# A change to a kernel

A Trainium2 kernel in raw Bass for eight cores. Each change is traced through the code before it is run; then its result is given, and at the end why.

## The inputs

From the reference program:

~~~python
kernel_name = 'mk_seq_preln_d1_jaxref_1024_8031fb'
def setup_inputs(seed: int = 0):
    np.random.seed(seed)
    _w = jnp.asarray
    def _L0_attn_setup():
        import jax, jax.numpy as jnp
        import numpy as np
        import math
        D_MODEL = 1024
        N_HEADS = 16
        DECAY_SCALE = 0.25
        def power_law_mask(n, decay_scale):
            i = jnp.arange(n)[:, None]
            j = jnp.arange(n)[None, :]
            delta = (i - j).astype(jnp.float32)
            decay = jnp.where(delta > 0, -decay_scale * jnp.log(jnp.maximum(delta, 1.0)), 0.0)
            return jnp.where(j > i, -jnp.inf, decay)
        key = jax.random.key(seed)
        ks = jax.random.split(key, 9)
        B, N, D = (2, 2048, D_MODEL)
        s = 1.0 / math.sqrt(D)
        return {'x': jax.random.normal(ks[0], (B, N, D), dtype=jnp.float32), 'Wq': jax.random.normal(ks[1], (D, D), dtype=jnp.float32) * s, 'bq': jnp.zeros((D,), dtype=jnp.float32), 'Wk': jax.random.normal(ks[2], (D, D), dtype=jnp.float32) * s, 'bk': jnp.zeros((D,), dtype=jnp.float32), 'Wv': jax.random.normal(ks[3], (D, D), dtype=jnp.float32) * s, 'bv': jnp.zeros((D,), dtype=jnp.float32), 'Wo': jax.random.normal(ks[4], (D, D), dtype=jnp.float32) * s, 'bo': jnp.zeros((D,), dtype=jnp.float32)}
    _L0_attn_in = _L0_attn_setup()
    def _L0_ffn_setup():
        import jax, jax.numpy as jnp
        import numpy as np
        OUT_FEATURES = 512
        IN_FEATURES = 512
        def _unfold_tt(G1, G2):
            W = jnp.einsum('abcd,cefg->abefdg', G1, G2)
            return W.reshape(OUT_FEATURES, IN_FEATURES)
        key = jax.random.key(seed)
        ks = jax.random.split(key, 5)
        std = np.sqrt(2.0 / IN_FEATURES).astype(np.float32)
        x = jax.random.normal(ks[0], (8, 4096, 2 * IN_FEATURES), dtype=jnp.float32)
        G1_R = jax.random.uniform(ks[1], (1, 32, 4, 32), jnp.float32, -std, std)
        G2_R = jax.random.uniform(ks[2], (4, 16, 1, 16), jnp.float32, -std, std)
        G1_I = jax.random.uniform(ks[3], (1, 32, 4, 32), jnp.float32, -std, std)
        G2_I = jax.random.uniform(ks[4], (4, 16, 1, 16), jnp.float32, -std, std)
        bias_real = jnp.zeros((OUT_FEATURES,), jnp.float32)
        bias_imag = jnp.zeros((OUT_FEATURES,), jnp.float32)
        return {'x': x, 'G1_R': G1_R, 'G2_R': G2_R, 'G1_I': G1_I, 'G2_I': G2_I, 'bias_real': bias_real, 'bias_imag': bias_imag}
    _L0_ffn_in = _L0_ffn_setup()
    _d = {
        "L0_attn_x": _L0_attn_in["x"],
        "L0_attn_Wq": _L0_attn_in["Wq"],
        "L0_attn_bq": _L0_attn_in["bq"],
        "L0_attn_Wk": _L0_attn_in["Wk"],
        "L0_attn_bk": _L0_attn_in["bk"],
        "L0_attn_Wv": _L0_attn_in["Wv"],
        "L0_attn_bv": _L0_attn_in["bv"],
        "L0_attn_Wo": _L0_attn_in["Wo"],
        "L0_attn_bo": _L0_attn_in["bo"],
        "L0_ffn_G1_R": _L0_ffn_in["G1_R"],
        "L0_ffn_G2_R": _L0_ffn_in["G2_R"],
        "L0_ffn_G1_I": _L0_ffn_in["G1_I"],
        "L0_ffn_G2_I": _L0_ffn_in["G2_I"],
        "L0_ffn_bias_real": _L0_ffn_in["bias_real"],
        "L0_ffn_bias_imag": _L0_ffn_in["bias_imag"],
    }
    _x0 = _d["L0_attn_x"]
    _d["L0_attn_x"] = jax.random.normal(jax.random.fold_in(jax.random.key(seed), 1), (8, 2048, 1024), dtype=_x0.dtype)
    del _x0
    return _d
~~~

## The kernel

This version passes the check below. Parts that the changes do not touch are left out, as marked.

~~~python
import numpy as np
import ml_dtypes
import math
from contextlib import ExitStack
import concourse.bass as bass
import concourse.mybir as mybir
from concourse.bass_utils import run_bass_kernel_spmd
F32 = mybir.dt.float32
BF16 = mybir.dt.bfloat16
AF = mybir.ActivationFunctionType
ALU = mybir.AluOpType
AX = mybir.AxisListType
SEQ, D, H, DK = 2048, 1024, 16, 64
NT = SEQ // 128
FT = D // 128
PAIRS = FT
NCH = SEQ // 512
DEC_W = 2432
QR = 10
STEPS = [(c, p, mt) for c in range(NCH) for p in range(PAIRS) for mt in range(4 * c + 4)]
# ... lines 21 to 41 stand in the diff
        plan.append({"st": list(steps), "fill": list(fill), "av": list(av), "dve": [], "act": [], "done": []})
        return plan[-1]
# ... lines 44 to 85 stand in the diff
            while at < len(passes) and (acc + passes[at][2] / 2 <= goal or j == n - 1):
                lab, k, w = passes[at]
                if fill and fill[-1][0] == lab:
                    fill[-1] = (lab, fill[-1][1], k + 1)
                else:
# ... lines 91 to 127 stand in the diff
                s["dve"].insert(0, ("BN", lab[1]))
    return plan
# ... lines 130 to 136 stand in the diff
        EVICT_AT[_lab] = _n + 1
_NORM = {lab[1]: e for e, s in enumerate(PLAN) for lab in s["dve"] if lab[0] == "A"}
# ... lines 139 to 141 left out
def build_program():
    nc = bass.Bass("TRN2", target_bir_lowering=False, dynamic_dma_scratch_size=8192)
    dx = nc.dram_tensor("x", [SEQ, D], F32, kind="ExternalInput").ap()
    dwq = nc.dram_tensor("wq", [D, D], F32, kind="ExternalInput").ap()
# ... lines 146 to 162 stand in the diff
        def sem(name):
# ... lines 164 to 181 stand in the diff
            if at is None:
                at = (top[0] + 31) // 32 * 32
                top[0] = at + size
            return nc.alloc_sbuf_tensor_at(name, [parts, cols], dt, offset=at), at
        KT, _ = place("KT", PAIRS * SEQ, BF16)
        V, at_v = place("V", NT * D, BF16)
        attnT, at_attn = place("attnT", NCH * PAIRS * 512, BF16)
        Wk, at_wk = place("Wk", FT * D, BF16)
        Wq, at_wq = place("Wq", FT * D, BF16)
        Wv, at_wv = place("Wv", FT * D, BF16)
        Wf, _ = place("Wf", FT * D, BF16)
        QT, _ = place("QT", QR * 512, BF16)
        xnT, at_xnT = place("xnT", FT * 512, BF16)
        PT, _ = place("PT", 4 * 1024, BF16)
# ... lines 196 to 216 stand in the diff
        B1, _ = place("B1", DEC_W, F32, at=at_v)
        B2, _ = place("B2", DEC_W, F32, at=at_v + 4 * DEC_W)
        xfirst, _ = place("xfirst", 4 * 1024, F32, at=at_attn)
# ... lines 220 to 232 stand in the diff
        pr = E(nc.psum_tensor("pr", [128, 512], F32))
        gp = [E(nc.psum_tensor(f"gp{j}", [128, 512], F32)) for j in range(2)]
        xnTv = xnT[:, :].rearrange("p (a n) -> p a n", a=FT)
        xn2Tv = xn2T[:, :].rearrange("p (s a n) -> p s a n", s=2, a=FT)
        def bank(lab):
            return gp[GROUP_AT[lab] % 2]
        def evicted(lab):
            return (s_eva if lab in ON_ACT else s_evd), EVICT_AT[lab]
        def x_tile(n):
            if n < 4:
# ... lines 243 to 248 stand in the diff
            return ((c * PAIRS + p) % QR) * 512
        def trim(c, mt):
# ... lines 251 to 254 left out
        def st_tile(g, no):
            return stP[g % 2][:, :].rearrange("p (h n) -> p h n", h=2)[:, :, no:512]
# ... lines 257 to 297 stand in the diff
                    s.dma_start(out=dout[t * 128:(t + 1) * 128, :],
                                in_=outb[:, (t % 2) * 1024:(t % 2 + 1) * 1024]).then_inc(s_out[t % 2], 16)
            s.wait_ge(s_out[0], 16 * NT // 2)
# ... lines 301 to 332 stand in the diff
                tmp3 = wtmp[:, :].rearrange("p (b e) -> p b e", b=32)
                if n == 0:
                    g.wait_ge(s_g, 32)
                else:
                    g.wait_ge(s_wfp, n)
                if k < 7:
                    r = (k + 1) // 2
                    if k == 0 or k % 2 == 1:
                        o1 = t * 256 + part * 128 + r * 32
                        o2 = t * 128 + part * 64 + r * 16
                        ins = g.tensor_mul(acc3 if k == 0 else tmp3,
                                           g1s[:, o1:o1 + 32].unsqueeze(2).to_broadcast([128, 32, 16]),
                                           g2s[:, o2:o2 + 16].unsqueeze(1).to_broadcast([128, 32, 16]))
                    else:
                        ins = g.tensor_add(wacc[:, :], wacc[:, :], wtmp[:, :])
                elif k == 7:
                    o = t * D + part * 512
                    ins = g.tensor_copy(Wf[:, o:o + 512], wacc[:, :])
                else:
                    o = (4 + t) * D + (1 - part) * 512
                    if part == 0:
                        ins = g.tensor_copy(Wf[:, o:o + 512], wacc[:, :])
# ... lines 355 to 390 stand in the diff
                o = (n % 4) * 16
                if n < NT:
                    src, got, val = x_tile(n)
                    v.wait_ge(got, val)
                else:
                    src = x2_tile(n - NT)
                    v.wait_ge(*evicted(("O", n - NT, 1)))
                v.bn_stats(stat[:, o:o + 6], src[:, 0:512]).then_inc(s_bn, 1)
                v.bn_stats(stat[:, o + 6:o + 12], src[:, 512:1024]).then_inc(s_bn, 1)
                v.wait_ge(s_bn, 2 * n + 2)
                v.bn_aggr(stat[:, o + 12:o + 14], stat[:, o:o + 12]).then_inc(s_stat, 1)
            def norm_apply(n):
                o = (n % 4) * 16
                src = x_tile(n)[0] if n < NT else x2_tile(n - NT)
                v.wait_ge(s_rstd, n + 1)
                if n >= 2:
                    v.wait_ge(s_grp, GROUP_AT[("T", n - 2)] + 1)
                v.tensor_scalar(xnrot[:, (n % 2) * 1024:(n % 2 + 1) * 1024], src, stat[:, o + 12:o + 13],
# ... lines 409 to 415 stand in the diff
                else:
                    v.wait_ge(s_mln, 1)
                    v.scalar_tensor_tensor(B1[:, :], B1[:, :], -0.25, B2[:, :], ALU.mult,
                                           ALU.add).then_inc(s_mask, 1)
            def evict(lab):
                what, ps = lab[0], bank(lab)
                v.wait_ge(s_grp, GROUP_AT[lab] + 1)
                if what == "T":
# ... lines 424 to 426 left out
                    else:
                        if n >= NT + 2:
                            v.wait_ge(s_grp, GROUP_AT[("F", n - NT - 2, 1)] + 1)
                        dst = xn2Tv[:, n % 2]
                    v.tensor_copy(dst, ps[:, :].bitcast(BF16).rearrange("p (a n) -> p a n", a=FT)
                                  ).then_inc(s_evd, 1)
                elif what == "V":
# ... lines 434 to 468 stand in the diff
                v.scalar_tensor_tensor(negc[:, c * 8:(c + 1) * 8], bexp[:, 0:8], -1.0, bexp[:, 8:16],
                                       ALU.mult, ALU.subtract).then_inc(s_negc, 1)
# ... lines 471 to 480 left out
            def normalise(n):
                if n == 2 * PAIRS:
                    v.wait_ge(s_wfp, 72)
                v.wait_ge(s_rc, n + 1)
                v.tensor_mul(attnT[:, n * 512:(n + 1) * 512], pv[:, :], recip[:, :]).then_inc(s_attn, 1)
            v.memset(cst[:, 0:1], 1e-5).then_inc(s_const, 1)
            v.memset(cst[:, 1:2], math.log(0.5)).then_inc(s_const, 1)
# ... lines 488 to 496 stand in the diff
                    if lab not in ON_ACT:
                        evict(lab)
                for g in s["av"]:
# ... lines 500 to 522 stand in the diff
                o = (n % 4) * 16
                a.wait_ge(s_stat, n + 1)
                if n == 0:
                    a.wait_ge(s_const, 4)
                a.activation(stat[:, o + 15:o + 16], stat[:, o + 13:o + 14], AF.Ln,
                             bias=cst[:, 0:1]).then_inc(s_rln, 1)
# ... lines 529 to 531 left out
            def mask(k):
                if k == 1:
                    a.wait_ge(s_mask, 1)
                    a.activation(B1[:, :], B1[:, :], AF.Ln).then_inc(s_mln, 1)
                else:
                    a.wait_ge(s_mask, 2)
                    a.activation(decay[:, :], B1[:, :], AF.Exp).then_inc(s_mdec, 1)
            def evict(lab):
                what, ps = lab[0], bank(lab)
                a.wait_ge(s_grp, GROUP_AT[lab] + 1)
# ... lines 542 to 550 stand in the diff
                        a.wait_ge(s_const, 5)
                    n = c * PAIRS + p - QR
# ... lines 553 to 556 left out
                    a.activation(QT[:, o:o + 512], ps[:, :], AF.Identity, bias=bq8[:, p:p + 1],
                                 scale=0.125).then_inc(s_eva, 1)
                elif what == "B":
                    c = lab[1]
                    if c >= 1:
                        a.wait_ge(s_negc, c)
# ... lines 563 to 576 stand in the diff
                if p == 0 and mt == 0:
                    a.wait_ge(s_negc, c + 1)
                a.wait_ge(s_st, g + 1)
# ... lines 580 to 586 stand in the diff
                    a.wait_ge(s_attn, n)
                a.activation(recip[:, :], pr[:, :], AF.Ln).then_inc(s_rl, 1)
# ... lines 589 to 608 left out
        def _(t):
            def group(lab, k0, k1):
                what, ps, u = lab[0], bank(lab), GROUP_AT[lab]
                if k0 == 0 and u >= 2:
                    t.wait_ge(*evicted(GROUPS[u - 2]))
                if what == "T":
                    n = lab[1]
                    o = (n % 2) * 1024
                    if k0 == 0:
                        t.wait_ge(s_xn, n + 1)
                        if n == 0:
# ... lines 620 to 632 stand in the diff
                                       start=(k == 0), stop=(k == FT - 1))
                elif what == "V":
                    i, half = lab[1], lab[2]
                    if k0 == 0:
                        t.wait_ge(*evicted(("T", i)))
                        if i == 0:
                            t.wait_ge(s_w["wv_" + "ab"[half]], 16)
                    j = i % 4
                    for k in range(k0, k1):
                        ins = t.matmul(ps[:, :], xnTv[:, k, j * 128:(j + 1) * 128],
# ... lines 643 to 675 stand in the diff
                                       Wo[:, k * D + ch * 512:k * D + (ch + 1) * 512],
                                       start=(k == 0), stop=(k == FT - 1))
                elif what == "F":
                    i, ch = lab[1], lab[2]
                    if k0 == 0 and ch == 0:
                        t.wait_ge(*evicted(("T", NT + i)))
                        if i == 0:
                            t.wait_ge(s_wfp, 72)
# ... lines 684 to 737 left out
def kernel(L0_attn_x, L0_attn_Wq, L0_attn_bq, L0_attn_Wk, L0_attn_bk,
# ... lines 739 to 741 left out
    x = np.ascontiguousarray(np.asarray(L0_attn_x, dtype=np.float32))
    wq = np.ascontiguousarray(np.asarray(L0_attn_Wq, dtype=np.float32))
# ... lines 744 to 752 stand in the diff
        np.asarray(L0_ffn_bias_imag, dtype=np.float32)]).reshape(1, D))
    def rows1(G):
        X = np.asarray(G, dtype=np.float32)[0].transpose(2, 1, 0)
        return np.broadcast_to(X[:, None], (32, 16, 4, 32)).reshape(512, 128)
    def rows2(G):
        Y = np.asarray(G, dtype=np.float32)[:, :, 0, :].transpose(2, 0, 1)
# ... lines 759 to 779 stand in the diff
    return out
~~~

## The check

Each version is built for the chip and then run in the instruction-level simulator with its race detector on. The run must end, and the outputs must be finite and agree with the reference within bounds. A version can fail by a data race, a semaphore race, a deadlock, NaN or inf, wrong values, a read of memory that it has not written, or a refusal by the build. The simulator fills memory that was never written with NaN and refuses most reads of bytes that still belong to an earlier tile. The race detector takes semaphore waits and drains, with what follows from them, as order. Queue order serves between TensorE's matmuls and transposes, except in the row-tile case below; on another engine it does not order a compute instruction's write after an earlier compute instruction's read, whatever the distance. It also counts as data races, when nothing orders them, two engines on one PSUM bank and 32-partition quadrant, reads included; two matmuls from different row tiles of one tiling mode into one bank and quadrant; and two Pool instructions in which different Q7 cores both read or both write the same 16 partitions, the cores being counted from each operand's start partition. A wait on an engine's compute instruction covers its earlier compute instructions. Most reads of SBUF or PSUM bytes last written under another tensor's name are refused, padding included.

## Change 1, to the kernel above

~~~diff
--- before.py
+++ after.py
@@ -21,21 +21,20 @@
 NSTEP = len(STEPS)
 def step_index(c, p, mt):
     return sum(PAIRS * (4 * cc + 4) for cc in range(c)) + p * (4 * c + 4) + mt
-PASSES = {"T": FT, "K": FT, "Q": FT, "V": FT, "N": 2, "B": 2, "BO": FT, "O": FT, "F": FT}
-COST = {"T": 2.0, "K": 8.0, "Q": 8.0, "V": 8.0, "N": 1.5, "B": 1.0, "BO": 8.0, "O": 8.0, "F": 8.0}
+PASSES = {"T": FT, "K": FT, "Q": FT, "V": FT, "N": 4, "B": 4, "O": FT, "F": FT}
+COST = {"T": 4.0, "K": 8.0, "Q": 8.0, "V": 8.0, "N": 2.0, "B": 1.0, "O": 8.0, "F": 8.0}
 def project(c):
     t = 4 * c
-    head = [("T", t), ("T", t + 1), ("V", t, 0), ("V", t, 1), ("V", t + 1, 0), ("T", t + 2),
-            ("V", t + 1, 1), ("T", t + 3)]
-    ks = [("K", c, p) for p in range(PAIRS)] + [("V", t + 2, 0)]
-    qs = [("Q", c, 0)]
-    for p in range(1, PAIRS):
-        qs += [("Q", c, p), ("N", c, p - 1)]
-    return head + ks + qs + [("V", t + 2, 1), ("N", c, PAIRS - 1), ("V", t + 3, 0), ("V", t + 3, 1), ("B", c)]
-def tile_tail(i):
-    return [("T", NT + i), ("F", i, 0), ("F", i, 1)]
+    out = [("T", t), ("T", t + 1), ("V", t, 0), ("V", t, 1), ("V", t + 1, 0), ("T", t + 2),
+           ("V", t + 1, 1), ("T", t + 3)]
+    out += [("K", c, p) for p in range(PAIRS)]
+    out += [("Q", c, p) for p in range(4)] + [("N", c, 0)]
+    out += [("Q", c, 4), ("Q", c, 5), ("N", c, 1), ("Q", c, 6), ("Q", c, 7), ("N", c, 2)]
+    return out + [("V", t + 2, 0), ("V", t + 2, 1), ("N", c, 3), ("V", t + 3, 0), ("B", c), ("V", t + 3, 1)]
 def oproj(i):
     return [("O", i, 0), ("O", i, 1)]
+def ffn(i):
+    return [("F", i, 0), ("F", i, 1)]
 def make_plan():
     plan = []
     def stretch(steps=(), fill=(), av=()):
@@ -44,42 +43,39 @@
     def whole(labels):
         return [(lab, 0, PASSES[lab[0]]) for lab in labels]
     s = stretch()
-    s["dve"] += [("S", 0), ("S", 1), ("A", 0), ("A", 1), ("S", 2), ("S", 3)]
-    s["act"] += [("R", 0), ("R", 1), ("R", 2), ("R", 3)]
+    s["dve"] += [("S", 0), ("S", 1), ("A", 0), ("S", 2), ("A", 1)]
+    s["act"] += [("R", 0), ("R", 1), ("R", 2)]
     s = stretch(fill=whole([("T", 0), ("T", 1)]))
-    s["dve"] += [("A", 2), ("A", 3), ("M", 0)]
+    s["dve"] += [("S", 3), ("A", 2), ("A", 3), ("M", 0)]
+    s["act"] += [("R", 3)]
+    s = stretch(fill=whole([("T", 2), ("T", 3)]))
     s["act"] += [("M", 1)]
-    s = stretch(fill=whole([("T", 2), ("T", 3)]))
-    s["dve"] += [("M", 2)]
-    s["act"] += [("M", 3)]
     for p in range(PAIRS):
-        stretch(fill=whole([("K", 0, p)]))
+        s = stretch(fill=whole([("K", 0, p)]))
+        if p == 0:
+            s["dve"] += [("M", 2)]
+        if p == 1:
+            s["act"] += [("M", 3)]
     for p in range(PAIRS):
-        stretch(fill=whole([("Q", 0, p)] + ([("N", 0, p - 1)] if p else [])))
+        stretch(fill=whole([("Q", 0, p)] + ([("N", 0, p // 2 - 1)] if p in (3, 5, 7) else [])))
     stretch(fill=whole([("V", 0, 0)]))
-    stretch(fill=whole([("N", 0, PAIRS - 1), ("V", 0, 1)]))["dve"] += [("S", 4)]
-    s = stretch(fill=whole([("V", 1, 0), ("V", 1, 1)]))
-    s["act"] += [("R", 4)]
-    s = stretch(fill=whole([("B", 0), ("V", 2, 0), ("V", 2, 1)]))
-    s["dve"] += [("A", 4), ("S", 5)]
-    s["act"] += [("R", 5)]
-    s = stretch(fill=whole([("V", 3, 0), ("V", 3, 1)]))
-    s["dve"] += [("A", 5)]
+    stretch(fill=whole([("V", 1, 0), ("N", 0, 3)]))
+    stretch(fill=whole([("V", 2, 0)]))
+    stretch(fill=whole([("B", 0), ("V", 3, 0)]))
     prev = []
     for c in range(NCH):
         gs = [g for g in range(NSTEP) if STEPS[g][0] == c]
         if c + 1 < NCH:
-            labels = project(c + 1)
+            labels = ([("V", t, 1) for t in range(4)] if c == 0 else []) + project(c + 1)
         else:
-            labels = [("BO", 0), ("BO", 1)] + oproj(0)
+            labels = oproj(0)
             for i in range(1, 12):
-                labels += oproj(i) + tile_tail(i - 1)
+                labels += oproj(i) + ([("T", NT)] if i == 1 else []) + ffn(i - 1) + [("T", NT + i)]
         passes = [(lab, k, COST[lab[0]] / PASSES[lab[0]]) for lab in labels for k in range(PASSES[lab[0]])]
         total = sum(w for _, _, w in passes)
         n = len(gs) // 2
         weight = [1.5 if STEPS[gs[2 * j]][2] == 0 and j else 1.0 for j in range(n)]
         at, acc, goal = 0, 0.0, 0.0
-        first = len(plan)
         for j in range(n):
             goal += total * weight[j] / sum(weight)
             fill = []
@@ -91,37 +87,37 @@
                     fill.append((lab, k, k + 1))
                 acc += w
                 at += 1
-            s = stretch(gs[2 * j:2 * j + 2], fill, prev)
+            stretch(gs[2 * j:2 * j + 2], fill, prev)
             prev = gs[2 * j:2 * j + 2]
-        if c + 1 < NCH:
-            t = 4 * (c + 1)
-            plan[first]["dve"] += [("S", t + 2), ("A", t + 2), ("S", t + 3)]
-            plan[first]["act"] += [("R", t + 2), ("R", t + 3)]
-            plan[first + 1]["dve"] += [("A", t + 3)]
-        if c + 2 < NCH:
-            t = 4 * (c + 2)
-            plan[-3]["dve"] += [("S", t)]
-            plan[-3]["act"] += [("R", t)]
-            plan[-2]["dve"] += [("A", t), ("S", t + 1)]
-            plan[-2]["act"] += [("R", t + 1)]
-            plan[-1]["dve"] += [("A", t + 1)]
-    stretch(fill=whole(tile_tail(11)), av=prev)
-    stretch(fill=whole(oproj(12)))
-    stretch(fill=whole(oproj(13)))
-    stretch(fill=whole([("T", NT + 12)] + oproj(14)))
-    stretch(fill=whole([("T", NT + 13), ("F", 12, 0), ("F", 12, 1)]))
-    stretch(fill=whole(oproj(15)))
-    stretch(fill=whole([("T", NT + 14), ("F", 13, 0), ("F", 13, 1)]))
-    stretch(fill=whole([("T", NT + 15), ("F", 14, 0), ("F", 14, 1)]))
-    stretch(fill=whole([("F", 15, 0), ("F", 15, 1)]))
+    stretch(fill=whole([("F", 11, 0)]), av=prev)
+    tail = ffn(11)[1:] + oproj(12) + oproj(13) + [("O", 14, 0), ("T", NT + 12), ("O", 14, 1), ("O", 15, 0),
+            ("T", NT + 13), ("O", 15, 1)] + ffn(12) + [("T", NT + 14)] + ffn(13) + [("T", NT + 15)] + ffn(14) + ffn(15)
+    for lab in tail:
+        stretch(fill=whole([lab]))
+    starts = {}
     for e, s in enumerate(plan):
         s["done"] = [lab for lab, k0, k1 in s["fill"] if k1 == PASSES[lab[0]]]
+        for lab, k0, k1 in s["fill"]:
+            if k0 == 0:
+                starts[lab] = e
+    for n in range(4, NT):
+        e = starts[("T", n)]
+        ea = e - 1 if n % 2 else e - 2
+        if n >= 6:
+            ea = max(ea, starts[("T", n - 2)] + 1)
+        assert ea < e
+        plan[ea]["dve"].append(("A", n))
+        plan[ea - 1]["dve"].append(("S", n))
+        plan[ea - 1]["act"].append(("R", n))
+    for e, s in enumerate(plan):
         for lab in s["done"]:
             if lab[0] == "O" and lab[2] == 1:
                 s["dve"].append(("S", NT + lab[1]))
                 s["act"].append(("R", NT + lab[1]))
                 plan[e + 1]["dve"].insert(0, ("A", NT + lab[1]))
-            if lab == ("N", lab[1], PAIRS - 1):
+            if lab[0] == "Q":
+                s["dve"].append(("SQ", lab[1], lab[2]))
+            if lab[0] == "N" and lab[2] == 3:
                 s["dve"].insert(0, ("BD", lab[1]))
                 s["act"].insert(0, ("BL", lab[1]))
             if lab[0] == "B":
@@ -130,7 +126,7 @@
 PLAN = make_plan()
 GROUPS = [lab for s in PLAN for lab in s["done"]]
 GROUP_AT = {lab: n for n, lab in enumerate(GROUPS)}
-ON_ACT = {lab for lab in GROUPS if lab[0] in ("K", "Q", "B") or (lab[0] == "T" and lab[1] >= NT + 12)}
+ON_ACT = {lab for lab in GROUPS if lab[0] in ("K", "Q", "B") or (lab[0] == "T" and (lab[1] < 4 or lab[1] >= NT + 12))}
 EVICT_AT = {}
 for _on in (True, False):
     for _n, _lab in enumerate([lab for lab in GROUPS if (lab in ON_ACT) == _on]):
@@ -146,17 +142,13 @@
     dwk = nc.dram_tensor("wk", [D, D], F32, kind="ExternalInput").ap()
     dwv = nc.dram_tensor("wv", [D, D], F32, kind="ExternalInput").ap()
     dwo = nc.dram_tensor("wo", [D, D], F32, kind="ExternalInput").ap()
-    dbq = nc.dram_tensor("bq", [D], F32, kind="ExternalInput").ap()
-    dbk = nc.dram_tensor("bk", [D], F32, kind="ExternalInput").ap()
-    dbv = nc.dram_tensor("bv", [D], F32, kind="ExternalInput").ap()
+    dcols = nc.dram_tensor("cols", [128, 528], F32, kind="ExternalInput").ap()
+    dbv = nc.dram_tensor("bv", [1, D], F32, kind="ExternalInput").ap()
     dbo = nc.dram_tensor("bo", [1, D], F32, kind="ExternalInput").ap()
     dbf = nc.dram_tensor("bfn", [1, D], F32, kind="ExternalInput").ap()
     dg1 = nc.dram_tensor("g1t", [512, 256], F32, kind="ExternalInput").ap()
     dg2 = nc.dram_tensor("g2t", [512, 128], F32, kind="ExternalInput").ap()
-    dident = nc.dram_tensor("ident", [128, 128], BF16, kind="ExternalInput").ap()
-    dgrid = nc.dram_tensor("dgrid", [128, DEC_W], F32, kind="ExternalInput").ap()
-    dhsel = nc.dram_tensor("hsel", [128, 32], BF16, kind="ExternalInput").ap()
-    dbsel = nc.dram_tensor("bsel", [64, 256], F32, kind="ExternalInput").ap()
+    dident = nc.dram_tensor("ident", [128, 160], BF16, kind="ExternalInput").ap()
     dout = nc.dram_tensor("out", [SEQ, D], F32, kind="ExternalOutput").ap()
     with ExitStack() as TOP:
         E = TOP.enter_context
@@ -164,18 +156,20 @@
             return E(nc.semaphore(name))
         s_x0 = [sem(f"x_first{j}") for j in range(4)]
         s_xr = [sem(f"x_ring{j}") for j in range(2)]
-        s_w = {n: sem(n) for n in ("wk_a", "wk_b", "wq_a", "wq_b", "wv_a", "wv_b", "wo_in")}
-        s_ident, s_sel, s_bias, s_grid, s_g, s_bv, s_bo, s_bf = (
-            sem(n) for n in ("ident_in", "sel_in", "bias_in", "grid_in", "g_in", "bv_in", "bo_in", "bf_in"))
+        s_res = [sem(f"res_ring{j}") for j in range(4)]
+        s_xb = [sem(f"res_plus_bo{j}") for j in range(4)]
+        s_fb = [sem(f"x2_plus_bf{j}") for j in range(4)]
+        s_w = {n: sem(n) for n in ("wk_0", "wk_1", "wk_b", "wq_a", "wq_b", "wv_a", "wv_b", "wo_in")}
+        s_ident, s_cols, s_g, s_bv = sem("ident_in"), sem("cols_in"), sem("g_in"), sem("bv_in")
         s_out = [sem("out_slot0"), sem("out_slot1")]
-        s_const, s_mmin, s_mask, s_bvb = sem("const_set"), sem("mask_min"), sem("mask_step"), sem("bv_wide")
+        s_const, s_grid, s_mmin, s_mask = sem("const_set"), sem("grid_set"), sem("mask_min"), sem("mask_step")
         s_mln, s_mdec = sem("mask_ln"), sem("mask_decay")
         s_bn, s_stat, s_rln, s_rstd, s_xn = (sem(n) for n in ("bn_part", "bn_set", "rstd_ln", "rstd_set", "xn_set"))
         s_grp, s_eva, s_evd = sem("group_done"), sem("evict_act"), sem("evict_dve")
         s_sq, s_bmax, s_bln, s_negc = (sem(n) for n in ("squared", "bound_max", "bound_ln", "negc_set"))
         s_st, s_exp, s_pm, s_av = (sem(n) for n in ("scores", "exp_done", "p_masked", "av_done"))
         s_rl, s_rc, s_attn = sem("den_ln"), sem("den_recip"), sem("attn_set")
-        s_wfp, s_wf, s_xb, s_fb = sem("wf_step"), sem("wf_set"), sem("x_plus_bo"), sem("x2_plus_bf")
+        s_wfp = sem("wf_step")
         top = [nc.sbuf_base]
         def place(name, cols, dt, at=None, parts=128):
             size = cols * (4 if dt == F32 else 2)
@@ -196,21 +190,18 @@
         xrot, _ = place("xrot", 2 * 1024, F32)
         xnrot, _ = place("xnrot", 2 * 1024, BF16)
         recip, _ = place("recip", 512, F32)
-        sqb, _ = place("sqb", 2 * 512, BF16)
+        wtmp, _ = place("wtmp", 512, F32)
         decay, _ = place("decay", DEC_W, BF16)
-        ident, _ = place("ident_s", 128, BF16)
-        hsel, _ = place("hsel_s", 32, BF16)
-        bsel, _ = place("bsel_s", 256, F32, parts=64)
+        ident, _ = place("ident_s", 160, BF16)
         ones64, _ = place("ones64", 64, BF16)
         cst, _ = place("cst", 4, F32)
-        bq, _ = place("bq_s", 8, F32)
+        cols, _ = place("cols_s", 528, F32)
         bq8, _ = place("bq8_s", 8, F32)
-        bk, _ = place("bk_s", 8, F32)
-        bv, _ = place("bv_s", 8, BF16)
+        bvB, _ = place("bvB", 1024, F32)
         stat, _ = place("stat", 4 * 16, F32)
-        nrm, _ = place("nrm", 32, F32, parts=64)
-        nrmx, _ = place("nrmx", 8, F32, parts=64)
-        nrml, _ = place("nrml", 8, F32, parts=64)
+        nrm, _ = place("nrm", 16, F32)
+        nrmx, _ = place("nrmx", 4, F32)
+        nrml, _ = place("nrml", 4, F32)
         bexp, _ = place("bexp", 16, F32)
         negc, _ = place("negc", 32, F32)
         assert top[0] <= nc.sbuf_usable_end
@@ -220,13 +211,11 @@
         g1s, _ = place("g1s", 4 * 256, F32, at=at_attn + 16384)
         g2s, _ = place("g2s", 4 * 128, F32, at=at_attn + 16384 + 4096)
         wacc, _ = place("wacc", 512, F32, at=at_attn + 16384 + 6144)
-        wtmp, _ = place("wtmp", 512, F32, at=at_attn + 16384 + 8192)
+        sqb, _ = place("sqb", 8 * 512, BF16, at=at_attn + 24576)
         Wo, _ = place("Wo", FT * D, BF16, at=at_wk)
         x2, _ = place("x2", 4 * 1024, F32, at=at_wv)
         outb, _ = place("outb", 2 * 1024, F32, at=at_wq)
-        bfB, _ = place("bfB", 1024, F32, at=at_wq + 8192)
-        bvB, _ = place("bvB", FT * 128, BF16, at=at_wq + 12288)
-        boB, _ = place("boB", 1024, F32, at=at_xnT)
+        xres, _ = place("xres", 2 * 1024, F32, at=at_wq + 8192)
         xn2T, _ = place("xn2T", 2 * FT * 128, BF16, at=at_xnT + 4096)
         stP = [E(nc.psum_tensor(f"stP{j}", [128, 1024], F32)) for j in range(2)]
         pv = E(nc.psum_tensor("pv", [128, 512], F32))
@@ -243,6 +232,9 @@
                 return xfirst[:, n * 1024:(n + 1) * 1024], s_x0[n], 16
             j = n - 4
             return xrot[:, (j % 2) * 1024:(j % 2 + 1) * 1024], s_xr[j % 2], 16 * (j // 2 + 1)
+        def res_tile(i):
+            at = xrot if i % 4 < 2 else xres
+            return at[:, (i % 2) * 1024:(i % 2 + 1) * 1024]
         def x2_tile(i):
             return x2[:, (i % 4) * 1024:(i % 4 + 1) * 1024]
         def q_slot(c, p):
@@ -257,41 +249,36 @@
         blk = E(nc.Block())
         @blk.sync
         def _(s):
-            def load_x(n, row):
+            def load_x(n):
                 dst, got, _ = x_tile(n)
-                s.dma_start(out=dst, in_=dx[row * 128:(row + 1) * 128, :]).then_inc(got, 16)
-            load_x(0, 0)
-            load_x(1, 1)
+                s.dma_start(out=dst, in_=dx[n * 128:(n + 1) * 128, :]).then_inc(got, 16)
+            load_x(0)
+            load_x(1)
             s.dma_start(out=ident[:, :], in_=dident).then_inc(s_ident, 16)
-            load_x(2, 2)
-            load_x(3, 3)
-            s.dma_start(out=B1[:, :], in_=dgrid).then_inc(s_grid, 16)
-            s.dma_start(out=bq[:, :], in_=dbq.rearrange("(t p) -> p t", p=128),
-                        allow_slow_non_contiguous=True).then_inc(s_bias, 16)
-            s.dma_start(out=bk[:, :], in_=dbk.rearrange("(t p) -> p t", p=128),
-                        allow_slow_non_contiguous=True).then_inc(s_bias, 16)
-            s.dma_start(out=hsel[:, :], in_=dhsel).then_inc(s_sel, 16)
-            s.dma_start(out=bsel[:, :], in_=dbsel).then_inc(s_sel, 16)
-            load_x(4, 4)
-            load_x(5, 5)
+            load_x(2)
+            load_x(3)
+            s.dma_start(out=cols[:, :], in_=dcols).then_inc(s_cols, 16)
+            s.wait_ge(s_w["wq_a"], 16)
+            s.dma_start(out=bvB[:, :], in_=dbv.partition_broadcast(128)).then_inc(s_bv, 16)
+            s.wait_ge(s_w["wv_a"], 16)
+            load_x(4)
+            load_x(5)
             s.dma_start(out=g1s[:, :].rearrange("p (t n) -> p t n", t=4),
                         in_=dg1.rearrange("(t p) n -> p t n", p=128)).then_inc(s_g, 16)
             s.dma_start(out=g2s[:, :].rearrange("p (t n) -> p t n", t=4),
                         in_=dg2.rearrange("(t p) n -> p t n", p=128)).then_inc(s_g, 16)
             for n in range(6, NT):
                 s.wait_ge(s_xn, n - 1)
-                load_x(n, n)
-            s.wait_ge(s_grp, GROUP_AT[("V", NT - 1, 1)] + 1)
-            s.wait_ge(s_grp, GROUP_AT[("Q", NCH - 1, PAIRS - 1)] + 1)
-            s.dma_start(out=boB[:, :], in_=dbo.partition_broadcast(128)).then_inc(s_bo, 16)
-            s.dma_start(out=bfB[:, :], in_=dbf.partition_broadcast(128)).then_inc(s_bf, 16)
+                load_x(n)
             for i in range(NT + 2):
                 if i < NT:
                     if i < 2:
                         s.wait_ge(s_xn, NT - 1 + i)
+                    elif i < 4:
+                        s.wait_ge(s_grp, GROUP_AT[("Q", NCH - 1, PAIRS - 1)] + 1)
                     else:
-                        s.wait_ge(*evicted(("O", i - 2, 1)))
-                    load_x(NT + i, i)
+                        s.wait_ge(*evicted(("O", i - 4, 1)))
+                    s.dma_start(out=res_tile(i), in_=dx[i * 128:(i + 1) * 128, :]).then_inc(s_res[i % 4], 16)
                 if i >= 2:
                     t = i - 2
                     s.wait_ge(*evicted(("F", t, 1)))
@@ -301,32 +288,20 @@
             s.wait_ge(s_out[1], 16 * NT // 2)
         @blk.gpsimd
         def _(g):
-            def weight(dst, src, half, got):
-                g.dma_start(out=dst[:, :].rearrange("p (t f) -> p t f", t=FT)[:, :, half * 512:(half + 1) * 512],
-                            in_=src.rearrange("(t p) f -> p t f", p=128)[:, :, half * 512:(half + 1) * 512]
-                            ).then_inc(got, 16)
-            weight(Wk, dwk, 0, s_w["wk_a"])
-            weight(Wk, dwk, 1, s_w["wk_b"])
-            weight(Wq, dwq, 0, s_w["wq_a"])
-            weight(Wq, dwq, 1, s_w["wq_b"])
-            weight(Wv, dwv, 0, s_w["wv_a"])
-            weight(Wv, dwv, 1, s_w["wv_b"])
-            g.dma_start(out=bv[:, :], in_=dbv.rearrange("(t p) -> p t", p=128),
-                        allow_slow_non_contiguous=True).then_inc(s_bv, 16)
-            def square(c, p):
-                n = c * PAIRS + p
-                if n >= 1:
-                    q = n - 1
-                    g.wait_ge(s_grp, GROUP_AT[("N", q // PAIRS, q % PAIRS)] + 1)
-                g.wait_ge(*evicted(("K", c, p)))
-                g.wait_ge(*evicted(("Q", c, p)))
-                qs = q_slot(c, p)
-                ks = p * SEQ + c * 512
-                g.tensor_mul(sqb[:, 0:512], QT[:, qs:qs + 512], QT[:, qs:qs + 512]).then_inc(s_sq, 1)
-                g.tensor_mul(sqb[:, 512:1024], KT[:, ks:ks + 512], KT[:, ks:ks + 512]).then_inc(s_sq, 1)
+            def weight(dst, src, c0, c1, got):
+                g.dma_start(out=dst[:, :].rearrange("p (t f) -> p t f", t=FT)[:, :, c0:c1],
+                            in_=src.rearrange("(t p) f -> p t f", p=128)[:, :, c0:c1]).then_inc(got, 16)
+            g.iota(B1[:, :], [[1, DEC_W]], base=-384, channel_multiplier=-1,
+                   allow_small_or_imprecise_dtypes=True).then_inc(s_grid, 1)
+            g.wait_ge(s_x0[1], 16)
+            weight(Wk, dwk, 0, 256, s_w["wk_0"])
+            weight(Wk, dwk, 256, 512, s_w["wk_1"])
+            weight(Wk, dwk, 512, 1024, s_w["wk_b"])
+            weight(Wq, dwq, 0, 512, s_w["wq_a"])
+            weight(Wq, dwq, 512, 1024, s_w["wq_b"])
+            weight(Wv, dwv, 0, 512, s_w["wv_a"])
+            weight(Wv, dwv, 512, 1024, s_w["wv_b"])
             def wf_step(n):
-                if n >= 72:
-                    return
                 u, k = divmod(n, 9)
                 part, t = divmod(u, 4)
                 acc3 = wacc[:, :].rearrange("p (b e) -> p b e", b=32)
@@ -355,36 +330,25 @@
                     else:
                         ins = g.tensor_scalar_mul(Wf[:, o:o + 512], wacc[:, :], -1.0)
                 ins.then_inc(s_wfp, 1)
-            for p in range(PAIRS):
-                square(0, p)
-            for c in (1, 2):
-                for p in range(PAIRS):
-                    for k in range(5):
-                        wf_step(((c - 1) * PAIRS + p) * 5 + k)
-                    square(c, p)
-            for p in range(PAIRS):
-                if p == 0:
-                    g.wait_ge(s_grp, GROUP_AT[("K", NCH - 1, PAIRS - 1)] + 1)
-                    g.dma_start(out=Wo[:, :].rearrange("p (t f) -> p t f", t=FT),
-                                in_=dwo.rearrange("(t p) f -> p t f", p=128)).then_inc(s_w["wo_in"], 16)
-                square(NCH - 1, p)
+            for n in range(72):
+                wf_step(n)
+            g.wait_ge(s_grp, GROUP_AT[("K", NCH - 1, PAIRS - 1)] + 1)
+            g.dma_start(out=Wo[:, :].rearrange("p (t f) -> p t f", t=FT),
+                        in_=dwo.rearrange("(t p) f -> p t f", p=128)).then_inc(s_w["wo_in"], 16)
             def plus_bo(i):
-                xt, got, val = x_tile(NT + i)
-                if i == 0:
-                    g.wait_ge(*evicted(("BO", 1)))
-                g.wait_ge(got, val)
-                g.tensor_add(xt, xt, boB[:, :]).then_inc(s_xb, 1)
+                g.wait_ge(s_res[i % 4], 16 * (i // 4 + 1))
+                g.dma_start(out=res_tile(i), in_=dbo.partition_broadcast(128),
+                            accum_op=ALU.add).then_inc(s_xb[i % 4], 16)
             def plus_bf(i):
-                if i == 0:
-                    g.wait_ge(s_bf, 16)
                 g.wait_ge(s_xn, NT + i + 1)
-                g.tensor_add(x2_tile(i), x2_tile(i), bfB[:, :]).then_inc(s_fb, 1)
-            plus_bo(0)
-            plus_bo(1)
+                g.dma_start(out=x2_tile(i), in_=dbf.partition_broadcast(128),
+                            accum_op=ALU.add).then_inc(s_fb[i % 4], 16)
+            for i in range(4):
+                plus_bo(i)
             for i in range(NT):
                 plus_bf(i)
-                if i + 2 < NT:
-                    plus_bo(i + 2)
+                if i + 4 < NT:
+                    plus_bo(i + 4)
         @blk.vector
         def _(v):
             def norm_stats(n):
@@ -409,7 +373,7 @@
                                 stat[:, o + 14:o + 15], ALU.subtract, ALU.mult).then_inc(s_xn, 1)
             def mask(k):
                 if k == 0:
-                    v.wait_ge(s_grid, 16)
+                    v.wait_ge(s_grid, 1)
                     v.tensor_scalar(B2[:, :], B1[:, :], 0.0, 1e30, ALU.min, ALU.mult).then_inc(s_mmin, 1)
                     v.wait_ge(s_mmin, 1)
                     v.tensor_scalar_max(B1[:, :], B1[:, :], 1.0).then_inc(s_mask, 1)
@@ -434,35 +398,43 @@
                     t, half = lab[1], lab[2]
                     if t == 0 and half == 0:
                         v.wait_ge(s_mdec, 1)
-                    v.tensor_copy(V[:, t * D + half * 512:t * D + (half + 1) * 512], ps[:, :]).then_inc(s_evd, 1)
+                        v.wait_ge(s_bv, 16)
+                    v.tensor_add(V[:, t * D + half * 512:t * D + (half + 1) * 512], ps[:, :],
+                                 bvB[:, half * 512:(half + 1) * 512]).then_inc(s_evd, 1)
                 elif what == "N":
-                    c, p = lab[1], lab[2]
-                    v.reduce_max(nrm[:, c * 8 + p:c * 8 + p + 1], ps[0:64, :], AX.X).then_inc(s_evd, 1)
-                elif what == "BO":
-                    ch = lab[1]
-                    if ch == 0:
-                        v.wait_ge(s_bo, 16)
-                    v.tensor_add(boB[:, ch * 512:(ch + 1) * 512], ps[:, :],
-                                 boB[:, ch * 512:(ch + 1) * 512]).then_inc(s_evd, 1)
+                    c, u = lab[1], lab[2]
+                    v.reduce_max(nrm[:, c * 4 + u:c * 4 + u + 1], ps[:, :], AX.X).then_inc(s_evd, 1)
                 elif what == "O":
                     i, ch = lab[1], lab[2]
-                    v.wait_ge(s_xb, i + 1)
+                    if ch == 0:
+                        v.wait_ge(s_xb[i % 4], 16 * (i // 4 + 1))
                     v.tensor_add(x2_tile(i)[:, ch * 512:(ch + 1) * 512], ps[:, :],
-                                 x_tile(NT + i)[0][:, ch * 512:(ch + 1) * 512]).then_inc(s_evd, 1)
+                                 res_tile(i)[:, ch * 512:(ch + 1) * 512]).then_inc(s_evd, 1)
                 elif what == "F":
                     i, ch = lab[1], lab[2]
                     if ch == 0:
-                        v.wait_ge(s_fb, i + 1)
+                        v.wait_ge(s_fb[i % 4], 16 * (i // 4 + 1))
                         if i >= 2:
                             v.wait_ge(s_out[i % 2], 16 * (i // 2))
                     o = (i % 2) * 1024 + ch * 512
                     v.tensor_add(outb[:, o:o + 512], ps[:, :],
                                  x2_tile(i)[:, ch * 512:(ch + 1) * 512]).then_inc(s_evd, 1)
+            def square(c, p):
+                n = c * 4 + p // 2
+                if n >= 2:
+                    v.wait_ge(s_grp, GROUP_AT[("N", (n - 2) // 4, (n - 2) % 4)] + 1)
+                v.wait_ge(*evicted(("K", c, p)))
+                v.wait_ge(*evicted(("Q", c, p)))
+                o = ((n % 2) * 4 + (p % 2) * 2) * 512
+                qs = q_slot(c, p)
+                ks = p * SEQ + c * 512
+                v.tensor_mul(sqb[:, o:o + 512], QT[:, qs:qs + 512], QT[:, qs:qs + 512]).then_inc(s_sq, 1)
+                v.tensor_mul(sqb[:, o + 512:o + 1024], KT[:, ks:ks + 512], KT[:, ks:ks + 512]).then_inc(s_sq, 1)
             def bound_max(c):
-                v.wait_ge(*evicted(("N", c, PAIRS - 1)))
+                v.wait_ge(*evicted(("N", c, 3)))
                 if c >= 1:
                     v.wait_ge(s_bln, c)
-                v.tensor_reduce(nrmx[:, :], nrm[:, 0:8 * (c + 1)].rearrange("r (c p) -> r p c", p=8), AX.X,
+                v.tensor_reduce(nrmx[:, :], nrm[:, 0:4 * (c + 1)].rearrange("r (c p) -> r p c", p=4), AX.X,
                                 ALU.max).then_inc(s_bmax, 1)
             def bound_neg(c):
                 v.wait_ge(*evicted(("B", c)))
@@ -488,9 +460,9 @@
             v.memset(cst[:, 2:3], 1e-18).then_inc(s_const, 1)
             v.memset(ones64[:, :], 1.0).then_inc(s_const, 1)
             for e, s in enumerate(PLAN):
-                if e == 2:
-                    v.wait_ge(s_bias, 32)
-                    v.tensor_scalar_mul(bq8[:, :], bq[:, :], 0.125).then_inc(s_const, 1)
+                if e == 3:
+                    v.wait_ge(s_cols, 16)
+                    v.tensor_scalar_mul(bq8[:, :], cols[:, 0:8], 0.125).then_inc(s_const, 1)
                 for g in s["st"]:
                     mask_mult(g)
                 for lab in s["done"]:
@@ -500,23 +472,19 @@
                     c, p, mt = STEPS[g]
                     if mt == 4 * c + 3:
                         normalise(c * PAIRS + p)
-                for what, n in s["dve"]:
+                for what, n, *p in s["dve"]:
                     if what == "S":
                         norm_stats(n)
                     elif what == "A":
                         norm_apply(n)
+                    elif what == "SQ":
+                        square(n, p[0])
                     elif what == "M":
                         mask(n)
                     elif what == "BD":
                         bound_max(n)
                     elif what == "BN":
                         bound_neg(n)
-                        if n == NCH - 1:
-                            v.wait_ge(s_bv, 16)
-                            v.wait_ge(s_grp, GROUP_AT[("Q", NCH - 1, PAIRS - 1)] + 1)
-                            v.tensor_copy(bvB[:, :].rearrange("p (a n) -> p a n", a=FT),
-                                          bv[:, :].unsqueeze(2).to_broadcast([128, FT, 128])
-                                          ).then_inc(s_bvb, 1)
         @blk.scalar
         def _(a):
             def norm_rstd(n):
@@ -542,9 +510,9 @@
                 if what == "K":
                     c, p = lab[1], lab[2]
                     if c == 0 and p == 0:
-                        a.wait_ge(s_bias, 32)
+                        a.wait_ge(s_cols, 16)
                     o = p * SEQ + c * 512
-                    a.activation(KT[:, o:o + 512], ps[:, :], AF.Identity, bias=bk[:, p:p + 1]).then_inc(s_eva, 1)
+                    a.activation(KT[:, o:o + 512], ps[:, :], AF.Identity, bias=cols[:, 8 + p:9 + p]).then_inc(s_eva, 1)
                 elif what == "Q":
                     c, p = lab[1], lab[2]
                     if c == 0 and p == 0:
@@ -563,14 +531,18 @@
                     a.activation(bexp[:, :], ps[:, 0:16], AF.Exp, bias=cst[:, 1:2], scale=0.5).then_inc(s_eva, 1)
                 elif what == "T":
                     n = lab[1]
-                    a.wait_ge(s_grp, GROUP_AT[("F", n - NT - 2, 1)] + 1)
-                    a.activation(xn2Tv[:, n % 2], ps[:, :].bitcast(BF16).rearrange("p (a n) -> p a n", a=FT),
+                    if n < NT:
+                        dst = xnTv[:, :, (n % 4) * 128:(n % 4 + 1) * 128]
+                    else:
+                        a.wait_ge(s_grp, GROUP_AT[("F", n - NT - 2, 1)] + 1)
+                        dst = xn2Tv[:, n % 2]
+                    a.activation(dst, ps[:, :].bitcast(BF16).rearrange("p (a n) -> p a n", a=FT),
                                  AF.Copy).then_inc(s_eva, 1)
             def bound_ln(c):
                 a.wait_ge(s_bmax, c + 1)
                 if c >= 1:
                     a.wait_ge(s_grp, GROUP_AT[("B", c - 1)] + 1)
-                a.activation(nrml[:, :], nrmx[:, :], AF.Ln, bias=cst[0:64, 2:3]).then_inc(s_bln, 1)
+                a.activation(nrml[:, :], nrmx[:, :], AF.Ln, bias=cst[:, 2:3]).then_inc(s_bln, 1)
             def exp(g):
                 c, p, mt = STEPS[g]
                 no = trim(c, mt)
@@ -580,7 +552,7 @@
                 if g >= 4:
                     a.wait_ge(s_av, g - 3)
                 a.activation(p_tile(g, no), st_tile(g, no), AF.Exp,
-                             bias=negc[:, c * 8 + p:c * 8 + p + 1]).then_inc(s_exp, 1)
+                             bias=negc[:, c * 8 + p % 2 * 4 + p // 2:][:, 0:1]).then_inc(s_exp, 1)
             def reciprocal(n, g):
                 a.wait_ge(s_av, g + 1)
                 if n >= 1:
@@ -620,13 +592,15 @@
                             t.wait_ge(s_ident, 16)
                     for k in range(k0, k1):
                         ins = t.transpose(ps[:, :].bitcast(BF16)[:, k * 128:(k + 1) * 128],
-                                          xnrot[:, o + k * 128:o + (k + 1) * 128], ident[:, :])
+                                          xnrot[:, o + k * 128:o + (k + 1) * 128], ident[:, 0:128])
                 elif what in ("K", "Q"):
                     c, p = lab[1], lab[2]
                     if k0 == 0 and what == "K" and p == 0:
                         t.wait_ge(*evicted(("T", 4 * c + 3)))
-                    if k0 == 0 and c == 0 and p % 4 == 0:
-                        t.wait_ge(s_w[("wk_" if what == "K" else "wq_") + "ab"[p // 4]], 16)
+                    if k0 == 0 and c == 0:
+                        piece = {"K": {0: "wk_0", 2: "wk_1", 4: "wk_b"}, "Q": {0: "wq_a", 4: "wq_b"}}[what].get(p)
+                        if piece:
+                            t.wait_ge(s_w[piece], 16)
                     W = Wk if what == "K" else Wq
                     for k in range(k0, k1):
                         ins = t.matmul(ps[:, :], W[:, k * D + p * 128:k * D + (p + 1) * 128], xnTv[:, k, :],
@@ -643,33 +617,27 @@
                                        Wv[:, k * D + half * 512:k * D + (half + 1) * 512],
                                        start=(k == 0), stop=(k == FT - 1))
                 elif what == "N":
-                    c, p = lab[1], lab[2]
+                    n = lab[1] * 4 + lab[2]
                     if k0 == 0:
-                        t.wait_ge(s_sq, 2 * (c * PAIRS + p) + 2)
-                        if c == 0 and p == 0:
-                            t.wait_ge(s_sel, 32)
+                        t.wait_ge(s_sq, 4 * n + 4)
+                        if n == 0:
+                            t.wait_ge(s_ident, 16)
                     for k in range(k0, k1):
-                        ins = t.matmul(ps[32 * k:32 * k + 32, :], hsel[:, :], sqb[:, k * 512:(k + 1) * 512],
+                        o = ((n % 2) * 4 + k) * 512
+                        ins = t.matmul(ps[32 * k:32 * k + 32, :], ident[:, 128:160], sqb[:, o:o + 512],
                                        start=True, stop=True, tile_position=(0, 32 * k), skip_group_check=True)
                 elif what == "B":
                     if k0 == 0:
                         t.wait_ge(s_bln, lab[1] + 1)
                     for k in range(k0, k1):
-                        ins = t.matmul(ps[:, 8 * k:8 * k + 8], bsel[:, k * 128:(k + 1) * 128], nrml[:, :],
+                        ins = t.matmul(ps[:, 4 * k:4 * k + 4], cols[:, 16 + k * 128:16 + (k + 1) * 128], nrml[:, :],
                                        start=True, stop=True, skip_group_check=True)
-                elif what == "BO":
-                    ch = lab[1]
-                    if k0 == 0 and ch == 0:
-                        t.wait_ge(s_w["wo_in"], 16)
-                        t.wait_ge(s_bvb, 1)
-                    for k in range(k0, k1):
-                        ins = t.matmul(ps[:, :], bvB[:, k * 128:(k + 1) * 128],
-                                       Wo[:, k * D + ch * 512:k * D + (ch + 1) * 512],
-                                       start=(k == 0), stop=(k == FT - 1))
                 elif what == "O":
                     i, ch = lab[1], lab[2]
                     if k0 == 0 and ch == 0 and i % 4 == 0:
                         t.wait_ge(s_attn, PAIRS * (i // 4 + 1))
+                        if i == 0:
+                            t.wait_ge(s_w["wo_in"], 16)
                     o = (i // 4) * PAIRS * 512 + (i % 4) * 128
                     for k in range(k0, k1):
                         ins = t.matmul(ps[:, :], attnT[:, o + k * 512:o + k * 512 + 128],
@@ -744,9 +712,9 @@
     wk = np.ascontiguousarray(np.asarray(L0_attn_Wk, dtype=np.float32))
     wv = np.ascontiguousarray(np.asarray(L0_attn_Wv, dtype=np.float32))
     wo = np.ascontiguousarray(np.asarray(L0_attn_Wo, dtype=np.float32))
-    bq = np.ascontiguousarray(np.asarray(L0_attn_bq, dtype=np.float32))
-    bk = np.ascontiguousarray(np.asarray(L0_attn_bk, dtype=np.float32))
-    bv = np.ascontiguousarray(np.asarray(L0_attn_bv, dtype=np.float32))
+    bq = np.asarray(L0_attn_bq, dtype=np.float32)
+    bk = np.asarray(L0_attn_bk, dtype=np.float32)
+    bv = np.ascontiguousarray(np.asarray(L0_attn_bv, dtype=np.float32)).reshape(1, D)
     bo = np.ascontiguousarray(np.asarray(L0_attn_bo, dtype=np.float32)).reshape(1, D)
     bfn = np.ascontiguousarray(np.concatenate([
         np.asarray(L0_ffn_bias_real, dtype=np.float32),
@@ -759,21 +727,21 @@
         return np.broadcast_to(Y[None], (32, 16, 4, 16)).reshape(512, 64)
     g1t = np.ascontiguousarray(np.concatenate([rows1(L0_ffn_G1_R), rows1(L0_ffn_G1_I)], axis=1))
     g2t = np.ascontiguousarray(np.concatenate([rows2(L0_ffn_G2_R), rows2(L0_ffn_G2_I)], axis=1))
-    ident = np.eye(128, dtype=ml_dtypes.bfloat16)
-    dgrid = (np.arange(DEC_W, dtype=np.float32)[None, :] - 384.0
-             - np.arange(128, dtype=np.float32)[:, None]).astype(np.float32)
-    hsel = np.zeros((128, 32), dtype=ml_dtypes.bfloat16)
-    hsel[0:64, 0] = 1
-    hsel[64:128, 1] = 1
-    bsel = np.zeros((64, 2, 128), dtype=np.float32)
+    ident = np.zeros((128, 160), dtype=ml_dtypes.bfloat16)
+    ident[:, 0:128] = np.eye(128, dtype=ml_dtypes.bfloat16)
+    ident[0:64, 128] = 1
+    ident[64:128, 129] = 1
+    cols = np.zeros((128, 528), dtype=np.float32)
+    cols[:, 0:8] = bq.reshape(8, 128).T
+    cols[:, 8:16] = bk.reshape(8, 128).T
     for h in range(2):
-        bsel[h, h] = 1
-        bsel[32 + h, h] = 1
-    bsel = np.ascontiguousarray(bsel.reshape(64, 256))
+        for par in range(2):
+            o = 16 + (h * 2 + par) * 128
+            cols[64 * par + h, o:o + 128] = 1
+            cols[64 * par + 32 + h, o:o + 128] = 1
     nc = _get_program()
-    shared = {"wq": wq, "wk": wk, "wv": wv, "wo": wo, "bq": bq, "bk": bk,
-              "bv": bv, "bo": bo, "bfn": bfn, "g1t": g1t, "g2t": g2t,
-              "ident": ident, "dgrid": dgrid, "hsel": hsel, "bsel": bsel}
+    shared = {"wq": wq, "wk": wk, "wv": wv, "wo": wo, "cols": cols,
+              "bv": bv, "bo": bo, "bfn": bfn, "g1t": g1t, "g2t": g2t, "ident": ident}
     in_maps = [dict(shared, x=np.ascontiguousarray(x[b])) for b in range(8)]
     res = run_bass_kernel_spmd(nc, in_maps, core_ids=list(range(8)))
     out = np.stack([np.asarray(r["out"], dtype=np.float32) for r in res.results])
~~~

### Trace

1. Hunks in order.
- Plan tables: `N` and `B` get 4 passes, `BO` goes, `project` is reordered, `tile_tail` becomes `ffn`.
- `make_plan`: new prologue, computed places for S/R/A of tiles 4..15, a new tail, and `SQ` items on Vector.
- `ON_ACT` gains T0..T3.
- DRAM: `cols` and a wider `ident` replace bq, bk, hsel, bsel and dgrid.
- Semaphores: `s_res`, `s_xb`, `s_fb` in fours, plus `wk_0`/`wk_1`.
- SBUF: `wtmp`, `cols`, `bvB` own space; `sqb` over attnT; `xres` over Wq; boB and bfB go.
- SP: residual loads into four slots.
- Pool: iota grid, Wf steps, bias adds as accumulating DMAs.
- Vector: squares, V plus bias, 128-row norms.
- Scalar: T0..T3 evictions, new negc column.
- PE: N in four column tiles, B in four blocks.
- Host: packed constants.

2. Does SBUF still fit? Big tiles: KT, V, attnT 3 x 32768 = 98304; Wk, Wq, Wv, Wf 65536; sum 163840. QT 10240, xnT 8192, PT 8192, xrot 8192, xnrot 4096, recip 2048, wtmp 2048 bring 206848. decay 4864, ident 320, ones64 128, cst 32, cols 2112, bq8 32, bvB 4096 bring 218432. stat 256, nrm 64, nrmx 32, nrml 32, bexp 64, negc 128 bring 219008. The Trainium skill's SBUF page gives 224 KiB active per partition on trn2; less the 8192 scratch set in `bass.Bass(...)` this is 221184. 2176 bytes remain for `nc.sbuf_base`, whose value is not printed. It probably fits.

3. Overlays on attnT. xfirst 0..16384, g1s to 20480, g2s to 22528, wacc to 24576, sqb 24576..32768. `normalise(24)` is the first write over sqb. It follows exp of chunk 3, which waits `s_negc` 4, behind B(3), behind N(3,3), the last sqb reader. `normalise(16)` waits `s_wfp` 72 before g1s is covered. Both are closed by waits.

4. Norm indices. Square n=0: o=0 for p=0 and 1024 for p=1, so sqb blocks are Q², K², Q², K². N pass k writes `ps[32*k:32*k+32]`, and all 128 rows are written before `reduce_max`. Host selector rows are 64*par+h and 64*par+32+h in block h*2+par. B writes columns 4k..4k+3, so bexp 0..7 is head 0 as par*4+u. The exp bias `c*8 + p % 2 * 4 + p // 2` picks the same column. Values agree.

5. Do the squares deadlock with N? Prologue: N(0,0) sits in Q3's stretch and needs `s_sq` 4, from Q0 and Q1's stretches. SQ(0,4) waits N(0,0), one stretch earlier. Chunk 0: total 249, 16 stretches, weights 19.5, unit 12.77. Goals 153.2, 172.4, 185.2, 204.3, 217.1, 236.2, 249. Q1 ends at 160 (j=10), N0 spans 176..178 (j=11); Q3 ends in j=11 and N1 at 196 is in j=12; Q5 is in j=12 and N2 at 214 in j=13; Q7 in j=13, N3 at 232 in j=14; B in j=15. Chunk 1: unit 6.11; N3 ends in j=29, B in j=30. No cycle.

6. Are tiles 6 and 7 loaded before their stats? T4 and T5 are in j=2, T6 and T7 start in j=4. A4 is in j=0, A5 in j=1, S6 and S7 in j=2, A6 and A7 in j=3. `load_x(7)` waits `s_xn` 6, given by A5. S9 is in j=14 of chunk 0, after A7. This holds.

7. New constants. iota gives -384 + j - p, the old dgrid. PE reads `cols` in B without waiting `s_cols`, but `t.wait_ge(s_bln, ...)` follows Scalar's own `a.wait_ge(s_cols, 16)`. bvB is waited by `v.wait_ge(s_bv, 16)` at V(0,0). T0..T3 evictions on Scalar count on `s_eva`, which `evicted` selects.

8. Residual ring, first trips. i=0,1 wait `s_xn` 15, 16; i=2,3 wait the last Q group before covering Wq with xres. i=4 waits `evicted(("O", 0, 1))`. Pool waits `s_res[i % 4]` before `plus_bo`, and Vector waits `s_xb[i % 4]` at 16*(i//4+1). The accumulate lands after the load it adds to. No race appears.

9. SP runs both loads and stores in one in-order loop. Iteration i issues load i, then for t = i-2 runs `s.wait_ge(*evicted(("F", t, 1)))`. Load i is therefore issued only after F(i-3,1) is evicted. Does the plan respect this? Middle trip i=5: load 5 needs F(2,1); the labels place `ffn(2)` with `oproj(3)`, ahead of `oproj(5)`. i=12 needs F(9,1), early enough. i=14 needs F(11,1), which `ffn(11)[1:]` puts ahead of O(12).

10. Last load, i=15. Iteration 14 issues load 14 and then waits for `evicted(("F", 12, 1))`. Only afterwards can iteration 15 wait O(11,1) and load tile 15 into `s_res[3]`. The new tail orders `("O", 14, 1), ("O", 15, 0), ("T", NT + 13), ("O", 15, 1)] + ffn(12)`. Each label is its own stretch, and Vector evicts `s["done"]` in plan order. At O(15,0) it runs `v.wait_ge(s_xb[3], 64)`.

11. Can `s_xb[3]` reach 64 otherwise? Its increments come only from `plus_bo(3)`, `(7)`, `(11)`, `(15)`, at 16 each. `plus_bo(15)` waits `s_res[3]` at 64, which needs loads 3, 7, 11 and 15. Load 15 stands behind the wait on F(12,1). F is not in `ON_ACT`, so its eviction is a Vector instruction queued behind O(15,0). The cycle is Vector O(15,0) -> Pool DMA 15 -> SP load 15 -> SP wait on F(12,1) -> Vector F(12,1). The old tail evicted F(12,1) in a stretch before `oproj(15)`, so it had no such cycle.

12. Do x2 slots race before that? O(i) overwrites the slot F(i-4,1) read; the same SP wait on F(i-3,1) orders it through `s_res` and `s_xb`. The wait that blocks is also an ordering here.

13. Weighing. Steps 3 to 8 and 12 found no race or wrong index; the space margin is thin but likely enough. The cycle of step 11 exists on every schedule, since every link is a queue order or a semaphore with one source. The forecast is a hang near the end, with Vector stopped at O(15,0) and SP at F(12,1).

Verdict before the run: it deadlocks (chance of passing: 3 in 100).

### Result

The version deadlocked.

~~~text
DeadlockException: Deadlock detected!
simulate(): machine quiescent with 5 timeline(s) still parked — deadlock:
  Core 0: DVE waits for PL, PL waits for SP, SP waits for DVE.
  Core 0: DVE is stuck at I-1337 (EventSemaphore, just before kernel.py:420): x2_plus_bf0 (Sem114) is 0 and must be >= 16. PL I-350 (DMACopy, kernel.py:344) would add 16, but comes 3 instructions after I-347, where PL is stuck; 3 more instructions would add to it.
  Core 0: PL is stuck at I-347 (EventSemaphore, just before kernel.py:340): res_ring3 (Sem109) is 0 and must be >= 16. SP I-127 (DMACopy, kernel.py:281) would add 16, but comes 3 instructions after I-124, where SP is stuck; 3 more instructions would add to it.
  Core 0: SP is stuck at I-124 (EventSemaphore, just before kernel.py:285): evict_dve (Sem145) is 65 and must be >= 67. DVE I-1338 (TensorTensor, kernel.py:420) would add 1, but comes 1 instruction after I-1337, where DVE is stuck; 70 more instructions would add to it.
  Core 0: PE is stuck at I-6305 (EventSemaphore, just before kernel.py:594): evict_dve (Sem145) is 65 and must be >= 66. DVE I-1338 (TensorTensor, kernel.py:420) would add 1, but comes 1 instruction after I-1337, where DVE is stuck; 70 more instructions would add to it.
  Core 0: ACT is stuck at I-2894 (EventSemaphore, just before kernel.py:560): av_done (Sem153) is 206 and must be >= 208. PE I-6323 (Matmult, kernel.py:691) would add 1, but comes 18 instructions after I-6305, where PE is stuck; 113 more instructions would add to it.
~~~

## Trying a fix

Vector stops in the F(0,0) eviction, where `x2_plus_bf0` is 0 of 16. That count comes from `plus_bf(0)`, which Pool issues only after `plus_bo(0)` to `plus_bo(3)`. Pool stands in `plus_bo(3)`: `res_ring3` is 0 of 16. SP issues load 3 in iteration 3, but iteration 2 first waits for F(0,1): `evict_dve` 65 of 67, behind F(0,0) on Vector. The change's four-deep `for i in range(4)` and `plus_bo(i + 4)` set this off, because SP kept its lag of two. Step 9 compared load i only with O(i). Pool also needs load i before `plus_bf(i - 3)`, so the slip recurs at every later i; step 11's load 15 is another case. Load i must precede the wait on F(i-3,1). A store lag of three supplies that and keeps step 12's order after F(i-4,1).

~~~diff
--- before.py
+++ after.py
@@ -271,5 +271,5 @@
                 s.wait_ge(s_xn, n - 1)
                 load_x(n)
-            for i in range(NT + 2):
+            for i in range(NT + 3):
                 if i < NT:
                     if i < 2:
@@ -280,6 +280,6 @@
                         s.wait_ge(*evicted(("O", i - 4, 1)))
                     s.dma_start(out=res_tile(i), in_=dx[i * 128:(i + 1) * 128, :]).then_inc(s_res[i % 4], 16)
-                if i >= 2:
-                    t = i - 2
+                if i >= 3:
+                    t = i - 3
                     s.wait_ge(*evicted(("F", t, 1)))
                     s.dma_start(out=dout[t * 128:(t + 1) * 128, :],
~~~

Load i now stands behind F(i-4,1), whose `plus_bf(i - 4)` Pool issues before `plus_bo(i)`. Load 15 needs F(11,1), which the tail puts before O(12). Store t is issued after load t+3, which needs O(t-1,1), so F(t+2) still gets its out slot. The loop's 19 iterations store all 16 tiles. The remaining risk is a race or wrong value that the early hang hid, above all in the accumulating DMAs or the left-out lines. Chance of passing: 85 in 100.

The patched version passed the check.

The run confirms that the deadlock is gone and that nothing which the early hang hid fails the check; the patched version was not run on a chip. The patch cures the fault and keeps the four-slot ring. For t up to 12, store t now follows load t+3. That load's slot wait is on the last Q group at t = 0 and on O(t-1,1) at t = 1 to 12; the plan puts either before F(t,1) anyway. The two edits ran together, neither alone.

## Why change 1 failed

Each queue stops at an unmet wait, so a queue that prefetches must not need more loads ahead of a step than the feeding queue issues before it waits for that step's result; the rule comes from code and message. The passing kernel ran `plus_bo(0)` and `plus_bo(1)` before `plus_bf(0)`, so load 1 was enough for a store lag of two. A chip would be harmed too (not run): the Trainium skill's page on debugging hangs lists an unsatisfiable set of semaphore waits as a cause.

The trace in hindsight. The outcome was reached by a wrong cause: a tail cycle that the run never meets. Steps 9 to 11 found the right SP mechanism but not Pool's order.

Step 1 is wrong to count dgrid among what `cols` and `ident` replace: Pool's `g.iota` replaces it, and nothing turned on this. Step 9: "early enough" is false. Load 12 waits for F(9,1), while F(9,0) needs `plus_bf(9)`, queued behind `plus_bo(12)`, which needs load 12. Step 13: "a hang near the end, with Vector stopped at O(15,0) and SP at F(12,1)" is false; they stop at F(0,0) and F(0,1).

The tail cycle is real by the code, but latent and not run alone. The patched version lacks it: load 15 follows F(11,1). Step 2 left the fit at "probably", for want of `nc.sbuf_base`; the program was built, so space sufficed.

To carry over. When a load ring or the prefetch of its consumer is deepened, compare the number of loads that the consumer queue needs before it issues what the issuing queue's store wait depends on with the number of loads sent before that wait. Test the first trip across every in-order queue, the one that adds the biases included.
